# Two-layer decayed attention block with quantized, LoRA and ternary feed-forward weights

A Trainium2 kernel in raw Bass for eight cores, and a series of changes to it. Each change is traced through the code, then its result is given.

The kernel runs two attention layers and their feed-forward parts for one sequence of 2048 tokens on one core. Tokens are handled in 16 chunks of 128 and 4 blocks of 512: each chunk is normalized into a half of `xnat`, transposed on `pe` into one of eight PSUM banks, and copied into `XN`, from which the projections and scores read. Large buffers are reused over time, so `P`, `R[0]` to `R[5]`, `XR` and `xnat` each hold several things in turn. Five instruction queues (`pe`, `dve`, `act`, `pool`, `sp`) run in trace order. Order between them comes from tokens, pairs of a semaphore and a count, that `emit` turns into waits; lists such as `freed`, `nat_free` and `stage_free` keep the tokens of the last users of a buffer.

## The inputs

The reference program's inputs, by name, type and shape, before any split over the cores:

~~~text
L0_attn_x: float32 [8, 2048, 1024]
L0_attn_Wq: float32 [1024, 1024]
L0_attn_Wk: float32 [1024, 1024]
L0_attn_Wv: float32 [1024, 1024]
L0_attn_Wo: float32 [1024, 1024]
L0_attn_Wd: float32 [1, 1024]
L0_attn_bd: float32 [1]
L0_attn_out_scale: float32 [1]
L0_ffn_kernel: float32 [1024, 1024]
L0_ffn_bias: float32 [1024]
L0_ffn_a: float32 [1024, 16]
L0_ffn_b: float32 [16, 1024]
L1_attn_W_write: float32 [1024, 1024]
L1_attn_W_read: float32 [1024, 1024]
L1_attn_decay: float32 []
L1_attn_log_alpha: float32 []
L1_ffn_W1: float32 [4096, 1024]
L1_ffn_b1: float32 [4096]
L1_ffn_W2: float32 [1024, 4096]
L1_ffn_b2: float32 [1024]
~~~

## The kernel

This version passes the check below.

~~~python
import numpy as np
import ml_dtypes
import concourse.bass as bass
import concourse.mybir as mybir
from concourse.bass_utils import run_bass_kernel_spmd
F32 = mybir.dt.float32
BF16 = mybir.dt.bfloat16
FP8 = mybir.dt.float8e4
AF = mybir.ActivationFunctionType
ALU = mybir.AluOpType
AX = mybir.AxisListType
D = 1024
T = 2048
NC8 = 8
NT = 4
TS = 512
NCH = 16
DFF = 4096
NF = 32
CH = 2064
PAD = 16
NEG = -1.0e30
MAGIC = 12582912.0
EPS_LN = 1.0e-5
EPS_BN = 1.0e-5
EPS_LD = 1.0e-8
S_RX, S_CT, S_B1, S_IN = 0, 16, 80, 112
S_N = 128
class Queue:
    def __init__(self, nc, ctx, name):
        cm = nc.semaphore("s_" + name)
        self.sem = cm.__enter__()
        ctx.append(cm)
        self.count = 0
        self.prog = []
    def do(self, fn, *after):
        self.count += 1
        self.prog.append((after, fn, self.sem, 1))
        return (self.sem, self.count)
    def quiet(self, fn, *after):
        self.prog.append((after, fn, None, 0))
    def emit(self, eng):
        seen = {}
        for after, fn, sem, inc in self.prog:
            for tok in after:
                if tok is None:
                    continue
                s, v = tok
                if seen.get(s.name, 0) < v:
                    seen[s.name] = v
                    eng.wait_ge(s, v)
            inst = fn(eng)
            if inst is not None and inc:
                inst.then_inc(sem, inc)
class Chan:
    def __init__(self, nc, ctx, name):
        cm = nc.semaphore("d_" + name)
        self.sem = cm.__enter__()
        ctx.append(cm)
        self.count = 0
    def dma(self, q, dst, src, *after, **kw):
        self.count += 16
        q.prog.append((after, lambda e: e.dma_start(dst, src, **kw), self.sem, 16))
        return (self.sem, self.count)
def build_nc():
    nc = bass.Bass("TRN2", target_bir_lowering=False)
    ctx = []
    def din(name, shape, dt=F32):
        return nc.dram_tensor(name, shape, dt, kind="ExternalInput").ap()
    x_in = din("x", [T, D])
    Wq = din("Wq", [D, D])
    Wk = din("Wk", [D, D])
    Wv = din("Wv", [D, D])
    WoT = din("WoT", [D, D])
    Wd = din("Wd", [1, D])
    kern = din("kern", [D, D])
    b0_in = din("b0", [1, D])
    aT_in = din("aT", [16, D])
    bm_in = din("bm", [16, D])
    Ww = din("Ww", [D, D])
    WrT = din("WrT", [D, D])
    W1T = din("W1T", [D, DFF])
    W2T = din("W2T", [DFF, D])
    b2_in = din("b2", [1, D])
    small_in = din("small", [128, S_N])
    tabF = din("tabF", [128, 2048])
    negT = din("negT", [128, 1024], BF16)
    ident_in = din("ident", [128, 128], BF16)
    out = nc.dram_tensor("out", [T, D], F32, kind="ExternalOutput").ap()
    res_d = nc.dram_tensor("res_d", [T, D], F32, kind="Internal").ap()
    bnc = nc.dram_tensor("bnc", [1, 16], F32, kind="Internal").ap()
    def sb(name, shape, dt):
        cm = nc.sbuf_tensor(name, shape, dt)
        h = cm.__enter__()
        ctx.append(cm)
        return h
    def chan(name):
        return Chan(nc, ctx, name)
    XN = sb("XN", [128, NC8 * CH], BF16)
    V = sb("V", [128, NCH * 1024], BF16)
    R = [sb(f"R{k}", [128, 8192], BF16) for k in range(6)]
    P = sb("P", [128, NCH * 512], BF16)
    XR = sb("XR", [128, 4096], F32)
    ident = sb("identS", [128, 128], BF16)
    MS = sb("MS", [128, 512], F32)
    CV = sb("CV", [128, 512], F32)
    b2r = sb("b2r", [128, 1024], F32)
    xnat = sb("xnat", [128, 2048], BF16)
    small = sb("smallS", [128, S_N], F32)
    col = sb("col", [128, 208], F32)
    A8 = sb("A8", [128, 1024], FP8)
    Rf = [r.ap().bitcast(F32) for r in R]
    R8 = [r.ap().bitcast(FP8) for r in R]
    PF = P.ap().bitcast(F32)
    mask = [Rf[0][:, 512 * k:512 * k + 512] for k in range(3)]
    Bc = Rf[0][:, 1536:2048]
    DT = Rf[0][:, 2048:2560]
    b0r = Rf[0][:, 2560:3584]
    NG = R[0][:, 7168:7680]
    A8b = sb("A8b", [128, 1024], FP8)
    A8s = [A8[:, :], A8b[:, :]]
    wdr = PF[:, 0:1024]
    wdj = P[:, 6144:7168]
    aTs = xnat[0:16, 0:1024]
    bms = xnat[0:16, 1024:2048]
    g_sb = R[1][:, 0:4096]
    slot4 = [Rf[3][:, 1024 * k:1024 * k + 1024] for k in range(4)]
    slot4 += [Rf[4][:, 1024 * k:1024 * k + 1024] for k in range(4)]
    rbuf = [slot4[c % 6] for c in range(NCH)]
    st_slot = [slot4[6], slot4[7], Rf[1][:, 2048:3072], Rf[1][:, 3072:4096]]
    pb = []
    for k in range(8):
        cm = nc.psum_tensor(f"pb{k}", [128, 512], F32)
        pb.append(cm.__enter__())
        ctx.append(cm)
    pbB = [b.ap().bitcast(BF16) for b in pb]
    pe = Queue(nc, ctx, "pe")
    dve = Queue(nc, ctx, "dve")
    act = Queue(nc, ctx, "act")
    pool = Queue(nc, ctx, "pool")
    sp = Queue(nc, ctx, "sp")
    ncol = [0]
    def cols(n=1):
        a = ncol[0]
        ncol[0] += n
        assert ncol[0] <= 208
        return col[:, a:a + n]
    c_eps, c_eld, c_mh = cols(), cols(), cols()
    st = [cols(12) for _ in range(2)]
    mv = [cols(2) for _ in range(3)]
    lnv = [cols() for _ in range(3)]
    rs = [cols() for _ in range(3)]
    r1 = [cols() for _ in range(3)]
    nm = [cols() for _ in range(3)]
    logit = cols(16)
    ldt = cols(16)
    ld = cols(16)
    wsum = small[:, S_CT:S_CT + 64]
    wmx = cols(5)
    wmr = cols()
    r0, s0 = cols(), cols()
    gs, gsr = cols(2), cols(2)
    thr, nthr = cols(2), cols(2)
    eg, gam, lg, alp = cols(), cols(), cols(), cols()
    rx = cols(16)
    osc = small[:, S_IN + 1:S_IN + 2]
    ldb_t = cols(16)
    def ps_ring():
        freed = [None] * 8
        nxt = [0]
        def take():
            b = nxt[0]
            nxt[0] = (b + 1) % 8
            return b
        return freed, take
    freed, take = ps_ring()
    def group(b, pairs, osl=None, before=None, firsts=None):
        n = len(pairs)
        tok = None
        for k, pr in enumerate(pairs):
            lhs, rhs = pr[0], pr[1]
            toks = list(pr[2:])
            if k == 0:
                toks += [freed[b]]
                if before is not None:
                    toks += list(before)
            o = pb[b][:, :] if osl is None else pb[b][:, 0:osl]
            fn = (lambda t, o=o, lhs=lhs, rhs=rhs, f=(k == 0), l=(k == n - 1):
                  t.matmul(o, lhs, rhs, start=f, stop=l))
            if k == n - 1:
                tok = pe.do(fn, *toks)
            else:
                pe.quiet(fn, *toks)
        return tok
    def xn(dc, t0, n):
        a = dc * CH + PAD + t0
        return XN[:, a:a + n]
    def xkey(dc, i):
        a = dc * CH + PAD - 1 + 128 * i
        return XN[:, a:a + 128]
    ch_c = [chan(f"c{k}") for k in range(9)]
    t_small = ch_c[0].dma(act, small[:, :], small_in)
    t_ident = ch_c[1].dma(act, ident[:, :], ident_in)
    dve.quiet(lambda v: v.memset(c_eps, EPS_LN))
    dve.quiet(lambda v: v.memset(c_eld, EPS_LD))
    t_cst = dve.do(lambda v: v.memset(c_mh, -0.5))
    t_z = None
    for dc in range(NC8):
        t_z = dve.do(lambda v, dc=dc: v.memset(XN[:, dc * CH:dc * CH + PAD], 0.0))
    def rows(w, k, n=1):
        if n == 1:
            return bass.AP(w.tensor, k * 128 * D, [[D, 128], [1, D]])
        return bass.AP(w.tensor, k * 128 * D, [[D, 128], [128 * D, n], [1, D]])
    ch_v = [chan(f"wv{k}") for k in range(8)]
    ch_o = [chan(f"wo{k}") for k in range(8)]
    t_v, t_o = [], []
    for k in range(8):
        t_v.append(ch_v[k].dma(pool, R[0][:, k * 1024:(k + 1) * 1024], rows(Wv, k)))
        t_o.append(ch_o[k].dma(pool, R[1][:, k * 1024:(k + 1) * 1024], rows(WoT, k)))
    xr = [XR[:, 1024 * k:1024 * k + 1024] for k in range(4)]
    xna = [xnat[:, 0:1024], xnat[:, 1024:2048]]
    ch_x = [chan(f"x{k}") for k in range(4)]
    ch_ys = [chan(f"ys{k}") for k in range(6)]
    xr_free = [None] * 4
    nat_free = [()] * 2
    st_free = [None] * 2
    seq = [0]
    def ln_stats(buf, *after):
        n = seq[0]
        seq[0] += 1
        a, b = n % 2, n % 3
        ta = dve.do(lambda v: v.bn_stats(st[a][:, 0:6], buf[:, 0:512]), st_free[a], after[0])
        tb = dve.do(lambda v: v.bn_stats(st[a][:, 6:12], buf[:, 512:1024]), after[-1])
        tc = dve.do(lambda v: v.bn_aggr(mv[b], st[a]), ta, tb)
        st_free[a] = tc
        td = act.do(lambda s: s.activation(lnv[b], mv[b][:, 1:2], AF.Ln, bias=c_eps), tc, t_cst)
        te = act.do(lambda s: s.activation(rs[b], lnv[b], AF.Exp, scale=-0.5), td)
        return n, b, tc, te
    def ln_norm(h, buf):
        n, b, tc, te = h
        o = xna[n % 2]
        tok = dve.do(lambda v: v.tensor_scalar(o, buf, mv[b][:, 0:1], rs[b], ALU.subtract, ALU.mult),
                     te, *nat_free[n % 2])
        return tok
    def ln_turn(h, tok):
        n = h[0]
        o = xna[n % 2]
        b = take()
        t = None
        for dc in range(NC8):
            fn = (lambda p, dc=dc: p.transpose(pbB[b][:, dc * 128:(dc + 1) * 128],
                                               o[:, dc * 128:(dc + 1) * 128], ident[:, :]))
            if dc == 0:
                pe.quiet(fn, tok, freed[b], t_ident)
            elif dc < 7:
                pe.quiet(fn)
            else:
                t = pe.do(fn)
        nat_free[n % 2] = (t,)
        return b, t
    XN3 = XN.ap().rearrange("p (a c) -> p a c", a=NC8)
    def ln_land(bt, c, eng):
        b, t = bt
        tok = eng.do(lambda v: (v.copy if eng is act else v.tensor_copy)(
            XN3[:, :, PAD + 128 * c:PAD + 128 * c + 128],
            pbB[b].rearrange("p (a c) -> p a c", a=NC8)), t, t_z)
        freed[b] = tok
        return tok
    Wvo = R[2]
    def ev_act_scale(o, b, scale, tok, *after):
        t = act.do(lambda s: s.activation(o, pb[b][:, :], AF.Copy, scale=scale), tok, *after)
        freed[b] = t
        return t
    def ev_act(o, b, tok, *after, n=512):
        t = act.do(lambda s: s.copy(o, pb[b][:, 0:n]), tok, *after)
        freed[b] = t
        return t
    banks = [take() for _ in range(8)]
    vo_done = [None] * 8
    for k in range(8):
        for dc in range(8):
            fn = (lambda t, k=k, dc=dc: t.matmul(
                pb[banks[dc]][:, :], R[0][:, k * 1024 + dc * 128:k * 1024 + (dc + 1) * 128],
                R[1][:, k * 1024:k * 1024 + 512], start=(k == 0), stop=(k == 7)))
            if k == 7:
                vo_done[dc] = pe.do(fn, t_v[k], t_o[k])
            else:
                pe.quiet(fn, t_v[k], t_o[k])
    wvo_tok = [None] * 16
    for dc in range(8):
        wvo_tok[2 * dc] = ev_act_scale(Wvo[:, dc * 1024:dc * 1024 + 512], banks[dc], osc, vo_done[dc], t_small)
    def vo_second(dc):
        b = take()
        tok = group(b, [(R[0][:, k * 1024 + dc * 128:k * 1024 + (dc + 1) * 128],
                         R[1][:, k * 1024 + 512:k * 1024 + 1024]) for k in range(8)])
        wvo_tok[2 * dc + 1] = ev_act_scale(Wvo[:, dc * 1024 + 512:dc * 1024 + 1024], b, osc, tok)
        return tok
    xn_tok = [None] * NCH
    h0 = [None] * NCH
    nrm = [None] * NCH
    lgt = [None] * NCH
    x_tok = [None] * NCH
    wd_tok = [None]
    def x_load(c):
        gate = t_o[6] if c == 0 else None
        x_tok[c] = ch_x[c % 4].dma(sp, xr[c % 4], bass.AP(x_in.tensor, c * 128 * D, [[D, 128], [1, D]]),
                                   xr_free[c % 4], gate)
    def ln0_a(c):
        h0[c] = ln_stats(xr[c % 4], x_tok[c])
    def ln0_b(c):
        nrm[c] = ln_norm(h0[c], xr[c % 4])
        xr_free[c % 4] = nrm[c]
        o = xna[h0[c][0] % 2]
        lgt[c] = dve.do(lambda v: v.scalar_tensor_tensor(
            wdj, o, 1.0, wdr, ALU.mult, ALU.mult, accum_out=logit[:, c:c + 1]),
            wd_tok[0], nrm[c], lgt[c - 1] if c else None)
        if c + 4 < NCH:
            x_load(c + 4)
    def ln0_c(c):
        bt = ln_turn(h0[c], nrm[c])
        nat_free[h0[c][0] % 2] += (lgt[c],)
        xn_tok[c] = ln_land(bt, c, act)
    for c in range(4):
        x_load(c)
    wd_tok[0] = ch_c[2].dma(sp, wdr, bass.AP(Wd.tensor, 0, [[0, 128], [1, D]]))
    ch_w = [chan(f"w{k}") for k in range(8)]
    t_ww, t_wr, t_q, t_k = [], [], [], []
    for k in range(2):
        t_ww.append(ch_w[k].dma(pool, R[3][:, k * 4096:(k + 1) * 4096], rows(Ww, 4 * k, 4), x_tok[3]))
        t_wr.append(ch_w[2 + k].dma(pool, R[4][:, k * 4096:(k + 1) * 4096], rows(WrT, 4 * k, 4)))
    t_vo2 = None
    for dc in range(8):
        t_vo2 = vo_second(dc)
        if dc == 1:
            ln0_a(0)
        if dc == 2:
            ln0_a(1)
            ln0_b(0)
        if dc == 3:
            ln0_a(2)
            ln0_b(1)
        if dc == 5:
            ln0_c(0)
        if dc == 6:
            ln0_a(3)
            ln0_b(2)
    ln0_c(1)
    vtok = [[None, None] for _ in range(NCH)]
    def vproj(c, W, wt):
        for hf in range(2):
            b = take()
            prs = []
            for dc in range(NC8):
                prs.append((xn(dc, 128 * c, 128), W[:, dc * 1024 + hf * 512:dc * 1024 + hf * 512 + 512],
                            wt[2 * dc + hf]) + ((xn_tok[c],) if dc == 0 else ()))
            tok = group(b, prs)
            vtok[c][hf] = ev_act(V[:, c * 1024 + hf * 512:c * 1024 + hf * 512 + 512], b, tok)
        return tok
    for c in range(NCH):
        if c + 4 < NCH:
            ln0_a(c + 4)
        if c + 3 < NCH:
            ln0_b(c + 3)
        if c + 2 < NCH:
            ln0_c(c + 2)
        t_vp = vproj(c, Wvo, wvo_tok)
    for k in range(2):
        t_q.append(ch_w[4 + k].dma(pool, R[0][:, k * 4096:(k + 1) * 4096], rows(Wq, 4 * k, 4), t_vo2))
        t_k.append(ch_w[6 + k].dma(pool, R[1][:, k * 4096:(k + 1) * 4096], rows(Wk, 4 * k, 4)))
    t_a = ch_c[4].dma(pool, aTs, aT_in, *nat_free[0])
    t_b = ch_c[5].dma(pool, bms, bm_in, *nat_free[1])
    t1 = act.do(lambda s: s.activation(eg, small[:, S_IN + 2:S_IN + 3], AF.Exp, scale=-1.0), t_small)
    t_al = act.do(lambda s: s.activation(alp, small[:, S_IN + 3:S_IN + 4], AF.Exp))
    t1 = dve.do(lambda v: v.tensor_scalar_add(gam, eg, 1.0), t1)
    t1 = dve.do(lambda v: v.reciprocal(gam, gam), t1)
    t_lg = act.do(lambda s: s.activation(lg, gam, AF.Ln), t1)
    t_rx = act.do(lambda s: s.activation(rx, small[:, S_RX:S_RX + 16], AF.Exp, scale=lg), t_lg)
    t1 = dve.do(lambda v: v.tensor_scalar(ldt, logit, small[:, S_IN:S_IN + 1], None, ALU.add), lgt[15])
    t1 = act.do(lambda s: s.activation(ldt, ldt, AF.Exp, scale=-1.0), t1)
    t1 = dve.do(lambda v: v.tensor_scalar_add(ldt, ldt, 1.0), t1)
    t1 = dve.do(lambda v: v.reciprocal(ldt, ldt), t1)
    t_ld = act.do(lambda s: s.activation(ld, ldt, AF.Ln, bias=c_eld), t1, t_cst)
    t_ldb = [None] * NT
    ldb_c = [ldb_t, logit, ldt]
    def ldb(j, i):
        return ldb_c[j][:, i:i + 1]
    for j in range(3):
        t_ldb[j] = dve.do(lambda v, j=j: v.tensor_tensor(
            ldb_c[j], ld, small[:, S_CT + 16 * j:S_CT + 16 * j + 16], ALU.mult), t_ld, t_small)
    Wp = XR.ap().bitcast(BF16)
    wp_tok = [None] * 16
    for dc in range(8):
        for hf in range(2):
            b = take()
            t_wm = group(b, [(R[3][:, k * 1024 + dc * 128:k * 1024 + (dc + 1) * 128],
                              R[4][:, k * 1024 + hf * 512:k * 1024 + hf * 512 + 512],
                              t_ww[k // 4], t_wr[k // 4]) for k in range(8)])
            wp_tok[2 * dc + hf] = ev_act_scale(
                Wp[:, dc * 1024 + hf * 512:dc * 1024 + hf * 512 + 512], b, alp, t_wm, t_al, *nrm[12:])
    G = R[5]
    g_tok = [None] * 16
    t_gm = None
    for dc in range(8):
        for hf in range(2):
            b = take()
            t_gm = group(b, [(R[0][:, k * 1024 + dc * 128:k * 1024 + (dc + 1) * 128],
                              R[1][:, k * 1024 + hf * 512:k * 1024 + hf * 512 + 512],
                              t_q[k // 4], t_k[k // 4]) for k in range(8)])
            g_tok[2 * dc + hf] = ev_act_scale(
                G[:, dc * 1024 + hf * 512:dc * 1024 + hf * 512 + 512], b, 1.0 / 32.0, t_gm)
    kqf = [Rf[3][:, 0:2048], Rf[3][:, 2048:4096], Rf[4][:, 0:2048], Rf[4][:, 2048:4096]]
    ch_kn = [chan(f"kn{k}") for k in range(4)]
    ch_t = [chan(f"t{k}") for k in range(3)]
    ngm = A8.ap().bitcast(BF16)
    t_b2 = ch_c[3].dma(sp, b2r[:, :], bass.AP(b2_in.tensor, 0, [[0, 128], [1, D]]))
    t_m1 = ch_c[6].dma(sp, MS[:, :], tabF[:, 1024:1536])
    t_c1 = ch_c[7].dma(sp, CV[:, :], tabF[:, 1536:2048])
    t_n1 = ch_c[8].dma(sp, ngm, negT[:, 512:1024])
    t_kn = []
    for k in range(4):
        t_kn.append(ch_kn[k].dma(sp, kqf[k], rows(kern, 2 * k, 2), t_wm))
    t_tab = ch_t[0].dma(sp, Rf[0][:, 1536:2560], tabF[:, 0:1024], t_gm)
    t_ng = ch_t[1].dma(sp, NG, negT[:, 0:512])
    t_b0 = ch_t[2].dma(sp, b0r, bass.AP(b0_in.tensor, 0, [[0, 128], [1, D]]))
    for k in range(4):
        t1 = dve.do(lambda v, k=k: v.reduce_max(wmx[:, k:k + 1], kqf[k], axis=AX.X,
                                                apply_absolute_value=True), t_kn[k])
    t1 = dve.do(lambda v: v.reduce_max(wmx[:, 4:5], wmx[:, 0:4], axis=AX.X), t1)
    t1 = pool.do(lambda g: g.tensor_reduce(wmr[0:1, :], wmx[:, 4:5], axis=AX.C, op=ALU.max), t1)
    ch_bn = chan("bn")
    t1 = ch_bn.dma(pool, bnc[0:1, 0:1], wmr[0:1, :], t1)
    t1 = ch_bn.dma(pool, wmr, bass.AP(bnc.tensor, 0, [[0, 128], [1, 1]]), t1)
    t1 = dve.do(lambda v: v.tensor_scalar_mul(s0, wmr, 1.0 / 7.0), t1)
    t_r0 = dve.do(lambda v: v.reciprocal(r0, s0), t1)
    t_kq = []
    for k in range(4):
        t1 = dve.do(lambda v, k=k: v.tensor_scalar(kqf[k], kqf[k], r0, MAGIC, ALU.mult, ALU.add), t_r0)
        t_kq.append(dve.do(lambda v, k=k: v.tensor_scalar(kqf[k], kqf[k], -MAGIC, s0, ALU.add, ALU.mult), t1))
    Wf = R[2]
    wf_tok = [None] * 16
    def lora(dc, hf):
        b = take()
        tok = pe.do(lambda t: t.matmul(pb[b][:, :], aTs[:, dc * 128:(dc + 1) * 128],
                                       bms[:, hf * 512:hf * 512 + 512], start=True, stop=True),
                    t_a, t_b, freed[b])
        nat_free[0] = nat_free[1] = (tok,)
        src = kqf[dc // 2][:, (dc % 2) * 1024 + hf * 512:(dc % 2) * 1024 + hf * 512 + 512]
        t = dve.do(lambda v: v.tensor_tensor(Wf[:, dc * 1024 + hf * 512:dc * 1024 + hf * 512 + 512],
                                             pb[b][:, :], src, ALU.add), tok, t_kq[dc // 2], t_vp)
        freed[b] = t
        wf_tok[2 * dc + hf] = t
    gt = [None] * 8
    def gproj(j):
        for ec in range(8):
            b = take()
            prs = [(G[:, dc * 1024 + ec * 128:dc * 1024 + (ec + 1) * 128], xn(dc, TS * j, TS),
                    g_tok[2 * dc + ec // 4]) for dc in range(8)]
            prs[0] = prs[0] + tuple(xn_tok[4 * j:4 * j + 4])
            tok = group(b, prs)
            gt[ec] = ev_act(g_sb[:, ec * 512:(ec + 1) * 512], b, tok, t_gm)
            yield ec, tok
    ch_st = [chan(f"st{k}") for k in range(4)]
    st_used = [None] * 4
    st_n = [0]
    st_land = [None] * 64
    def stat_load(u):
        k = u % 4
        if u < 32:
            dc, q = divmod(u, 4)
            src = bass.AP(W1T.tensor, 128 * dc * DFF + q * 1024, [[DFF, 128], [1, 1024]])
        else:
            src = rows(W2T, u - 32)
        fr = st_used[k] if u >= 4 else wf_tok[15]
        st_land[u] = ch_st[k].dma(sp, st_slot[k], src, fr)
    def stat_unit(n=1):
        for _ in range(n):
            u = st_n[0]
            if u >= 64:
                return
            st_n[0] += 1
            k = u % 4
            st_used[k] = act.do(lambda s, k=k, u=u: s.activation(
                st_slot[k], st_slot[k], AF.Abs, accum_out=wsum[:, u:u + 1]), st_land[u], t_ldb[2])
            if u + 4 < 64:
                stat_load(u + 4)
    t_thr = [None]
    ch_bt = chan("bt")
    def thr_sums():
        dve.quiet(lambda v: v.reduce_sum(gs[:, 0:1], wsum[:, 0:32], axis=AX.X), st_used[3])
        tb = dve.do(lambda v: v.reduce_sum(gs[:, 1:2], wsum[:, 32:64], axis=AX.X))
        t1 = pool.do(lambda g: g.tensor_reduce(gsr[0:1, :], gs, axis=AX.C, op=ALU.add), tb)
        t1 = ch_bt.dma(sp, bnc[0:1, 2:4], gsr[0:1, :], t1)
        t_thr[0] = ch_bt.dma(sp, gsr, bass.AP(bnc.tensor, 2, [[0, 128], [1, 2]]), t1)
    def thr_scale():
        t1 = pool.do(lambda g: g.tensor_scalar(gsr, gsr, 1.0 / (DFF * D), EPS_BN, ALU.mult, ALU.add), t_thr[0])
        pool.quiet(lambda g: g.tensor_scalar(thr, gsr, 0.5, None, ALU.mult), t1)
        t_thr[0] = pool.do(lambda g: g.tensor_scalar(nthr, gsr, -0.5, None, ALU.mult))
    mk_free = [None] * 3
    mk_tok = {}
    p_tok = [None] * NCH
    sgrp = [(j, i) for j in range(NT) for i in range(4 * j, NCH)]
    def mask_make(n):
        if n >= len(sgrp):
            return
        j, i = sgrp[n]
        k = i - 4 * j
        m = n % 3
        if k < 4:
            w = 128 * (k + 1)
            u0 = 384 - 128 * k
            t1 = dve.do(lambda v: v.scalar_tensor_tensor(
                mask[m][:, 0:w], DT[:, u0:u0 + w], ld[:, i:i + 1], NG[:, u0:u0 + w], ALU.mult, ALU.add),
                t_ld, t_tab, t_ng, mk_free[m])
            mk_tok[n] = act.do(lambda s: s.activation(mask[m][:, 0:w], mask[m][:, 0:w], AF.Exp), t1)
        else:
            mk_tok[n] = act.do(lambda s: s.activation(
                mask[m], Bc, AF.Exp, bias=ldb(j, i), scale=ld[:, i:i + 1]), t_ldb[j], t_tab, mk_free[m])
    def scores0(j):
        for i in range(4 * j, NCH):
            n = sgrp.index((j, i))
            k = i - 4 * j
            w = 128 * (k + 1) if k < 4 else 512
            m = n % 3
            b = take()
            tok = group(b, [(xn(ec, 128 * i, 128), g_sb[:, ec * 512:ec * 512 + w], gt[ec], xn_tok[i])
                            for ec in range(8)], osl=w)
            mask_make(n + 2)
            t3 = dve.do(lambda v, i=i, b=b, m=m, w=w: v.tensor_tensor(
                P[:, i * 512:i * 512 + w], pb[b][:, 0:w], mask[m][:, 0:w], ALU.mult), tok, mk_tok[n])
            mk_free[m] = t3
            freed[b] = t3
            p_tok[i] = t3
            yield k
    xb_tok = [None] * NCH
    xl_tok = [None] * NCH
    y_tok = [None] * NCH
    b2_tok = [None] * NCH
    ch_xp = [chan(f"xp{k}") for k in range(6)]
    def resid_load(c):
        fr = wf_tok[15] if c < 6 else y_tok[c - 6]
        xl_tok[c] = ch_xp[c % 6].dma(pool, rbuf[c], bass.AP(x_in.tensor, c * 128 * D, [[D, 128], [1, D]]), fr)
    def resid_bias(c):
        xb_tok[c] = pool.do(lambda g: g.tensor_add(rbuf[c], rbuf[c], b0r), xl_tok[c], t_b0)
    ln1_open = []
    def out0(c):
        bs = [take(), take()]
        m = c % 4
        n_s = NCH - c
        seqs = []
        for hf in range(2):
            for d in range(8):
                seqs.append((hf, xn(d, 128 * c, 128), Wf[:, d * 1024 + hf * 512:d * 1024 + hf * 512 + 512],
                             (wf_tok[2 * d + hf],)))
            for i in range(c, NCH):
                seqs.append((hf, P[:, i * 512 + 128 * m:i * 512 + 128 * m + 128],
                             V[:, i * 1024 + hf * 512:i * 1024 + hf * 512 + 512], (p_tok[i], vtok[i][hf])))
        tot = 8 + n_s
        cnt = [0, 0]
        toks = [None, None]
        for hf, lhs, rhs, af in seqs:
            f, l = cnt[hf] == 0, cnt[hf] == tot - 1
            cnt[hf] += 1
            af = af + ((freed[bs[hf]],) if f else ())
            fn = (lambda t, hf=hf, lhs=lhs, rhs=rhs, f=f, l=l:
                  t.matmul(pb[bs[hf]][:, :], lhs, rhs, start=f, stop=l))
            if l:
                toks[hf] = pe.do(fn, *af)
            else:
                pe.quiet(fn, *af)
        buf = rbuf[c]
        te = []
        for hf in range(2):
            t = dve.do(lambda v, hf=hf: v.tensor_tensor(
                buf[:, hf * 512:hf * 512 + 512], pb[bs[hf]][:, :], buf[:, hf * 512:hf * 512 + 512], ALU.add),
                toks[hf], xb_tok[c])
            freed[bs[hf]] = t
            te.append(t)
        h = ln_stats(buf, te[0], te[1])
        b = h[1]
        ta = dve.do(lambda v: v.tensor_scalar_add(r1[b], rs[b], 1.0), h[3])
        tb = dve.do(lambda v: v.tensor_scalar(nm[b], mv[b][:, 0:1], rs[b], -1.0, ALU.mult, ALU.mult))
        tn = ln_norm(h, buf)
        tr = act.do(lambda s: s.activation(buf, buf, AF.Identity, bias=nm[b], scale=r1[b]), tn, tb)
        b2_tok[c] = pool.do(lambda g: g.tensor_add(buf, buf, b2r[:, :]), tr, t_b2)
        ln1_open.append((c, h, tn))
        return toks[1]
    def turn1():
        c, h, tn = ln1_open.pop(0)
        bt = ln_turn(h, tn)
        xn_tok[c] = ln_land(bt, c, dve)
    def scores1(j):
        for i in range(4 * j + 4):
            k = i - 4 * j
            off = 128 * k if k > 0 else 0
            n = TS - off
            b = take()
            prs = [(xkey(ec, i), xn(ec, TS * j + off, n)) for ec in range(8)]
            prs[0] = prs[0] + (xn_tok[i], t_z) + tuple(xn_tok[4 * j:4 * j + 4])
            tok = group(b, prs, osl=n)
            a = i * 512
            if k >= 0:
                t = dve.do(lambda v, b=b, a=a, off=off, n=n: v.tensor_tensor(
                    P[:, a + off:a + 512], pb[b][:, 0:n], MS[:, 0:n], ALU.mult), tok, t_ms)
            else:
                t = dve.do(lambda v, b=b, a=a, k=k: v.scalar_tensor_tensor(
                    P[:, a:a + 512], pb[b][:, :], rx[:, -k - 1:-k], CV[:, :], ALU.mult, ALU.mult),
                    tok, t_rx, t_cv)
            freed[b] = t
            p_tok[i] = t
            yield i
    def pv1(c):
        m = c % 4
        buf = rbuf[c]
        for hf in range(2):
            b = take()
            tok = group(b, [(P[:, i * 512 + 128 * m:i * 512 + 128 * m + 128],
                             V[:, i * 1024 + hf * 512:i * 1024 + hf * 512 + 512], p_tok[i], vtok[i][hf])
                            for i in range(c + 1)])
            t = dve.do(lambda v, hf=hf, b=b: v.tensor_tensor(
                buf[:, hf * 512:hf * 512 + 512], pb[b][:, :], buf[:, hf * 512:hf * 512 + 512], ALU.add),
                tok, b2_tok[c])
            freed[b] = t
        y_tok[c] = ch_ys[c % 6].dma(pool, bass.AP(res_d.tensor, c * 128 * D, [[D, 128], [1, D]]), buf, t)
    xrs = [XR[:, 1024 * k:1024 * k + 1024] for k in range(4)]
    stage = st_slot + xrs
    ch_g = [chan(f"g{k}") for k in range(8)]
    stage_free = [None] * 8
    order = [0, 1, 2, 3] * 8 + [0, 1, 4, 5, 6, 7] * 6
    q_n = [0]
    q_a = [None, None]
    w1_tok = [None] * 4
    w2_tok = [None] * NF
    def w1q(fb, dc, f0, n):
        a = (fb % 2) * 8192 + dc * 1024 + f0
        return R8[5 if fb < 2 else 2][:, a:a + n]
    def w2q(fc, c0, n):
        a = (fc % 16) * 1024 + c0
        return R8[fc // 16][:, a:a + n]
    def quant_unit(*after):
        u = q_n[0]
        if u >= 64:
            return
        q_n[0] += 1
        s = order[u]
        if u < 32:
            fb, dc = divmod(u, 8)
            src = bass.AP(W1T.tensor, 128 * dc * DFF + fb * 1024, [[DFF, 128], [1, 1024]])
            dst = w1q(fb, dc, 0, 1024)
            e = 0
        else:
            fc = u - 32
            src = rows(W2T, fc)
            dst = w2q(fc, 0, 1024)
            e = 1
        t = ch_g[s].dma(sp, stage[s], src, stage_free[s])
        a = u % 2
        ta = dve.do(lambda v: v.tensor_scalar(A8s[a], stage[s], nthr[:, e:e + 1], None, ALU.is_lt, saturate=False),
                    t, q_a[a], t_thr[0])
        return (u, s, a, e, dst, ta)
    def quant_land(hq, *after):
        u, s, a, e, dst, ta = hq
        tb = dve.do(lambda v: v.scalar_tensor_tensor(
            dst, stage[s], thr[:, e:e + 1], A8s[a], ALU.is_gt, ALU.subtract, saturate=False), ta, *after)
        q_a[a] = tb
        stage_free[s] = tb
        if u < 32:
            w1_tok[u // 8] = tb
        else:
            w2_tok[u - 32] = tb
    q_open = []
    def quant(n, *after):
        for _ in range(n):
            hq = quant_unit()
            if hq is not None:
                q_open.append(hq)
            while len(q_open) > (1 if hq is not None else 0):
                quant_land(q_open.pop(0), *after)
    t_o0 = [None] * NCH
    mask_make(0)
    mask_make(1)
    for ec, t_g in gproj(0):
        pass
    t1 = dve.do(lambda v: v.scalar_tensor_tensor(MS[:, :], MS[:, :], lg, ngm, ALU.mult, ALU.add),
                t_lg, t_m1, t_n1)
    t_ms = act.do(lambda s: s.activation(MS[:, :], MS[:, :], AF.Exp), t1)
    t_cv = act.do(lambda s: s.activation(CV[:, :], CV[:, :], AF.Exp, scale=lg), t_c1)
    for j in range(NT):
        for k in scores0(j):
            if j == 0 and 6 <= k < 14:
                lora(k - 6, 0)
                lora(k - 6, 1)
            if j > 0 and k % 2 == 1:
                stat_unit()
        if j == 0:
            for u in range(4):
                stat_load(u)
            for c in range(6):
                resid_load(c)
            for c in range(4):
                resid_bias(c)
        for m in range(4):
            c = 4 * j + m
            t_o0[c] = out0(c)
            if m > 0:
                turn1()
            if m == 0 and j > 0 and j < 3:
                resid_load(c + 4)
                resid_load(c + 5)
            if m == 2 and j < 3:
                resid_bias(4 * j + 4)
                resid_bias(4 * j + 5)
            stat_unit(3)
            if c == 9:
                thr_sums()
        if j + 1 < NT:
            for ec, t_g in gproj(j + 1):
                if ec % 2 == 1:
                    stat_unit()
            turn1()
        if j == 2:
            thr_scale()
            for k in range(4):
                stage_free[k] = st_used[k]
        t_v1 = None
        for m in range(4):
            if j == 3 and m == 2:
                turn1()
            t_v1 = vproj(4 * j + m, Wp, wp_tok)
            stat_unit()
            if j == 2:
                quant(1, t_g)
            if j == 3:
                quant(2, t_o0[15])
        for i in scores1(j):
            if i % 2 == 1:
                stat_unit()
                if j == 2:
                    quant(1, t_g)
                if j == 3:
                    for k in range(4):
                        stage_free[4 + k] = stage_free[4 + k] or t_v1
                    quant(1, t_o0[15])
        for m in range(4):
            c = 4 * j + m
            pv1(c)
            stat_unit()
            if j == 2:
                quant(2 if m < 2 else 1, t_g)
            if j == 3:
                quant(3, t_o0[15])
            if m in (1, 2) and j < 3:
                resid_load(c + 5)
            if m == 3 and j < 3:
                resid_bias(4 * j + 6)
                resid_bias(4 * j + 7)
    def hid(fc):
        return V[:, fc * 512:fc * 512 + 512]
    h_tok = [None] * NF
    def ffn1(j, fc):
        fb, f0 = fc // 8, (fc % 8) * 128
        b = take()
        prs = [(w1q(fb, dc, f0, 128), xn(dc, TS * j, TS)) for dc in range(8)]
        prs[0] = prs[0] + (w1_tok[fb],)
        tok = group(b, prs)
        t = act.do(lambda s: s.activation(hid(fc), pb[b][:, :], AF.Relu,
                                          bias=small[:, S_B1 + fc:S_B1 + fc + 1]), tok)
        freed[b] = t
        h_tok[fc] = t
    r_tok = [None] * NCH
    ch_out = [chan(f"out{k}") for k in range(6)]
    ch_yl = [chan(f"yl{k}") for k in range(6)]
    out_tok = [None] * NCH
    def res_load(c):
        fr = out_tok[c - 6] if c >= 6 else None
        r_tok[c] = ch_yl[c % 6].dma(sp, rbuf[c], bass.AP(res_d.tensor, c * 128 * D, [[D, 128], [1, D]]),
                                    fr, y_tok[c], *(y_tok[10:] if c < 6 else ()))
    def out1(c):
        m = c % 4
        buf = rbuf[c]
        for hf in range(2):
            b = take()
            tok = group(b, [(hid(fc)[:, 128 * m:128 * m + 128], w2q(fc, hf * 512, 512),
                             h_tok[fc], w2_tok[fc]) for fc in range(NF)])
            t = dve.do(lambda v, hf=hf, b=b: v.tensor_tensor(
                buf[:, hf * 512:hf * 512 + 512], pb[b][:, :], buf[:, hf * 512:hf * 512 + 512], ALU.add),
                tok, r_tok[c])
            freed[b] = t
        out_tok[c] = ch_out[c % 6].dma(sp, bass.AP(out.tensor, c * 128 * D, [[D, 128], [1, D]]), buf, t)
    for j in range(NT):
        for fc in range(NF):
            ffn1(j, fc)
            if j == 0 and fc == 0:
                quant(21)
                for c in range(6):
                    res_load(c)
        for m in range(4):
            c = 4 * j + m
            out1(c)
            if c + 6 < NCH:
                res_load(c + 6)
    sp.prog.append((tuple(out_tok[10:]), lambda e: None, None, 0))
    with nc.Block() as blk:
        @blk.tensor
        def _(t):
            pe.emit(t)
        @blk.vector
        def _(v):
            dve.emit(v)
        @blk.scalar
        def _(s):
            act.emit(s)
        @blk.gpsimd
        def _(g):
            pool.emit(g)
        @blk.sync
        def _(s):
            sp.emit(s)
    for cm in reversed(ctx):
        cm.__exit__(None, None, None)
    return nc
def _tables():
    f = np.float32
    p = np.arange(128)[:, None]
    u = np.arange(512)[None, :]
    tab = np.empty((128, 2048), dtype=f)
    tab[:, 0:512] = p - u
    tab[:, 512:1024] = np.maximum(p - (u - 384) - 1, 0)
    tab[:, 1024:1536] = np.maximum(u - 1 - p, 0)
    tab[:, 1536:2048] = u + 0 * p
    neg = np.empty((128, 1024), dtype=f)
    neg[:, 0:512] = np.where(p - (u - 384) - 1 >= 0, 0.0, NEG)
    neg[:, 512:1024] = np.where(u > p, 0.0, NEG)
    small = np.zeros((128, S_N), dtype=f)
    for m in range(16):
        small[:, S_RX + m] = 128 * (m + 1) - 1 - np.arange(128)
    for j in range(4):
        for i in range(16):
            small[:, S_CT + 16 * j + i] = 128 * i - 512 * j - 1
    return tab, neg.astype(ml_dtypes.bfloat16), small
def kernel(L0_attn_x, L0_attn_Wq, L0_attn_Wk, L0_attn_Wv, L0_attn_Wo,
           L0_attn_Wd, L0_attn_bd, L0_attn_out_scale, L0_ffn_kernel,
           L0_ffn_bias, L0_ffn_a, L0_ffn_b, L1_attn_W_write, L1_attn_W_read,
           L1_attn_decay, L1_attn_log_alpha, L1_ffn_W1, L1_ffn_b1, L1_ffn_W2,
           L1_ffn_b2):
    f = np.float32
    def c(x):
        return np.ascontiguousarray(np.asarray(x, dtype=f))
    x = c(L0_attn_x)
    tab, neg, small = _tables()
    small[:, S_B1:S_B1 + 32] = np.asarray(L1_ffn_b1, dtype=f).reshape(32, 128).T
    for k, v in enumerate((L0_attn_bd, L0_attn_out_scale, L1_attn_decay, L1_attn_log_alpha)):
        small[:, S_IN + k] = np.asarray(v, dtype=f).reshape(-1)[0]
    shared = {
        "Wq": c(L0_attn_Wq),
        "Wk": c(L0_attn_Wk),
        "Wv": c(L0_attn_Wv),
        "WoT": c(np.asarray(L0_attn_Wo).T),
        "Wd": c(np.asarray(L0_attn_Wd).reshape(1, D)),
        "kern": c(L0_ffn_kernel),
        "b0": c(np.asarray(L0_ffn_bias).reshape(1, D)),
        "aT": c(np.asarray(L0_ffn_a).T),
        "bm": c(L0_ffn_b),
        "Ww": c(L1_attn_W_write),
        "WrT": c(np.asarray(L1_attn_W_read).T),
        "W1T": c(np.asarray(L1_ffn_W1).T),
        "W2T": c(np.asarray(L1_ffn_W2).T),
        "b2": c(np.asarray(L1_ffn_b2).reshape(1, D)),
        "small": small,
        "tabF": tab,
        "negT": neg,
        "ident": np.eye(128, dtype=f).astype(ml_dtypes.bfloat16),
    }
    n = x.shape[0]
    in_maps = []
    for ci in range(n):
        m = dict(shared)
        m["x"] = np.ascontiguousarray(x[ci])
        in_maps.append(m)
    nc = build_nc()
    res = run_bass_kernel_spmd(nc, in_maps, core_ids=list(range(n)))
    out = np.stack([np.asarray(r["out"]) for r in res.results], axis=0)
    return out.astype(np.float32)
~~~

## The check

Each version is built for the chip and then run in the instruction-level simulator with its race detector on. The run must end, and the outputs must be finite and agree with the reference within bounds. A version can fail by a data race (a PSUM bank conflict among them), a semaphore race, a deadlock, NaN or inf, wrong values, a read of memory that it has not written, or a refusal by the build. The simulator fills memory that was never written with NaN and refuses most reads of bytes that still belong to an earlier tile.

## Change 1, to the kernel above

~~~diff
--- before.py
+++ after.py
@@ -121,8 +121,8 @@
     A8s = [A8[:, :], A8b[:, :]]
     wdr = PF[:, 0:1024]
     wdj = P[:, 6144:7168]
-    aTs = xnat[0:16, 0:1024]
-    bms = xnat[0:16, 1024:2048]
+    aTs = P[0:16, 2048:3072]
+    bms = P[0:16, 3072:4096]
     g_sb = R[1][:, 0:4096]
     slot4 = [Rf[3][:, 1024 * k:1024 * k + 1024] for k in range(4)]
     slot4 += [Rf[4][:, 1024 * k:1024 * k + 1024] for k in range(4)]
@@ -367,8 +367,8 @@
     for k in range(2):
         t_q.append(ch_w[4 + k].dma(pool, R[0][:, k * 4096:(k + 1) * 4096], rows(Wq, 4 * k, 4), t_vo2))
         t_k.append(ch_w[6 + k].dma(pool, R[1][:, k * 4096:(k + 1) * 4096], rows(Wk, 4 * k, 4)))
-    t_a = ch_c[4].dma(pool, aTs, aT_in, *nat_free[0])
-    t_b = ch_c[5].dma(pool, bms, bm_in, *nat_free[1])
+    t_a = ch_c[4].dma(pool, aTs, aT_in)
+    t_b = ch_c[5].dma(pool, bms, bm_in)
     t1 = act.do(lambda s: s.activation(eg, small[:, S_IN + 2:S_IN + 3], AF.Exp, scale=-1.0), t_small)
     t_al = act.do(lambda s: s.activation(alp, small[:, S_IN + 3:S_IN + 4], AF.Exp))
     t1 = dve.do(lambda v: v.tensor_scalar_add(gam, eg, 1.0), t1)
@@ -443,7 +443,6 @@
         tok = pe.do(lambda t: t.matmul(pb[b][:, :], aTs[:, dc * 128:(dc + 1) * 128],
                                        bms[:, hf * 512:hf * 512 + 512], start=True, stop=True),
                     t_a, t_b, freed[b])
-        nat_free[0] = nat_free[1] = (tok,)
         src = kqf[dc // 2][:, (dc % 2) * 1024 + hf * 512:(dc % 2) * 1024 + hf * 512 + 512]
         t = dve.do(lambda v: v.tensor_tensor(Wf[:, dc * 1024 + hf * 512:dc * 1024 + hf * 512 + 512],
                                              pb[b][:, :], src, ALU.add), tok, t_kq[dc // 2], t_vp)
~~~

The change places `aTs` and `bms` in columns 2048 to 4095 of `P` instead of `xnat`, and drops the `nat_free` waits and update that went with the old place. Two things are to be checked: whether those columns of `P` hold the loaded data until the last `lora` matmul has read them, and whether `nat_free` still covers every reader of `xnat` before `out0` normalizes into it.

`aTs` is now columns 2048 to 3071 of `P` and `bms` columns 3072 to 4095. `wdr` covers columns 0 to 2047 and `wdj` 6144 to 7167, so the loads land on free bytes. `scores0(0)` then writes `P[:, i * 512:i * 512 + w]`: i = 4 takes 2048 to 2559, and i = 5 to 7 reach 4095. The i = 4 multiply on `dve` waits for `tok` of its own score group and for `mk_tok[n]`. `lora(0, 0)` and `lora(0, 1)` are traced at k = 6, so they are the 17th and 18th matmuls on `pe` after that group. The multiply and their reads of the same columns are unordered, which is a race.

Later calls lose their data outright. Group i = 8 takes the bank of group i = 4 and waits on its multiply through `freed[b]`, so `lora(2, 0)`, queued behind it, reads columns 2304 to 2431 after scores replaced them.

For `xnat`, `nat_free` holds the transposes and `lgt[c]` of chunks 14 and 15, and the `ln_norm` calls n = 16 and 17 wait on them. That place holds.

Verdict: it fails with a data race.

Result: the version failed with a data race.

~~~text
RaceCondition: Single-core race (core 0)
WRITE(P) without proper synchronization with prior op READ(P) which is PE instruction #890, but this WRITE is only synchronized with PE instructions through #872.
Prior Instruction I-1062 :  PE Matmult out=[dt.float32@pb0_set:[[512, 128], [1, 512]]] in=[dt.bfloat16@P_set+3584:[[8192, 16], [1, 512]], dt.bfloat16@P_set+2048:[[8192, 16], [1, 128]]] start_tensor_calc=True stop_tensor_calc=True tile_size=(32, 128) tile_position=(0, 0)  update:S[s_pe]++1
Current Instruction I-5722 : DVE TensorTensor out=[dt.bfloat16@P_set+2048:[[8192, 128], [1, 512]]] in=[dt.float32@pb4_set:[[512, 128], [1, 512]], dt.float32@R0_set+512:[[4096, 128], [1, 512]]] op=AluOpType.mult  update:S[s_dve]++1
~~~

## Change 2, to the kernel above

~~~diff
--- before.py
+++ after.py
@@ -339,12 +339,9 @@
         if dc == 3:
             ln0_a(2)
             ln0_b(1)
-        if dc == 5:
-            ln0_c(0)
         if dc == 6:
             ln0_a(3)
             ln0_b(2)
-    ln0_c(1)
     vtok = [[None, None] for _ in range(NCH)]
     def vproj(c, W, wt):
         for hf in range(2):
@@ -357,6 +354,7 @@
             vtok[c][hf] = ev_act(V[:, c * 1024 + hf * 512:c * 1024 + hf * 512 + 512], b, tok)
         return tok
     for c in range(NCH):
+        ln0_c(c)
         if c + 4 < NCH:
             ln0_a(c + 4)
         if c + 3 < NCH:
~~~

The change takes `ln0_c(0)` and `ln0_c(1)` out of the stretch around the `vo_second` loop, and runs each `ln0_c(c)` at the top of its own `vproj` iteration. Two things are to be checked: whether each `vproj(c)` is traced with `xn_tok[c]` already set, and whether every `ln0_b` finds in `nat_free` the transposes that last read its half of `xnat`.

For c = 0 and 1 the call at the loop top sets `xn_tok[c]` before `vproj` uses it. For c from 2 on, the kept `ln0_c(c + 2)` sets it two iterations earlier and the new call sets it again. The first place holds.

`xna[n % 2]` gives chunks 0 and 2 the same half, `xnat[:, 0:1024]`. `ln0_b(2)` is traced at `dc == 6`, and its `ln_norm` waits on `te` and `*nat_free[n % 2]`. `ln_turn` fills that entry, and for chunk 0 it now runs in the later `vproj` loop, so the tuple is still `()`. `te` of chunk 2 stands on `act` just behind the copy that empties the bank of `vo_second(3)`. Chunk 0's transposes stand on `pe` behind `vo_second(4)` to `vo_second(7)`, 32 matmuls further. The write of chunk 2 and those reads are unordered: a race on `xnat`.

`ln0_b(3)` meets the same empty entry in the other half, and the repeated `ln0_c(2)` reads a half already given to chunk 4. Both are traced after `ln0_b(2)`, which is met first.

Verdict: it fails with a data race.

Result: the version failed with a data race.

~~~text
RaceCondition: Single-core race (core 0)
WRITE(xnat) without proper synchronization with prior op READ(xnat) which is PE instruction #129, but this WRITE is only synchronized with PE instructions through #96.
Prior Instruction I-201 :  PE Matmult out=[dt.bfloat16@pb0_set:[[1024, 128], [1, 128]]] in=[dt.bfloat16@identS_set:[[128, 128], [1, 128]], dt.bfloat16@xnat_set:[[2048, 128], [1, 128]]] start_tensor_calc=True stop_tensor_calc=True is_transpose=True tile_size=(128, 128) tile_position=(0, 0) 
[cut]
~~~

## Change 3, to the kernel above

~~~diff
--- before.py
+++ after.py
@@ -367,8 +367,8 @@
     for k in range(2):
         t_q.append(ch_w[4 + k].dma(pool, R[0][:, k * 4096:(k + 1) * 4096], rows(Wq, 4 * k, 4), t_vo2))
         t_k.append(ch_w[6 + k].dma(pool, R[1][:, k * 4096:(k + 1) * 4096], rows(Wk, 4 * k, 4)))
-    t_a = ch_c[4].dma(pool, aTs, aT_in, *nat_free[0])
-    t_b = ch_c[5].dma(pool, bms, bm_in, *nat_free[1])
+    t_a = ch_c[4].dma(pool, aTs, aT_in)
+    t_b = ch_c[5].dma(pool, bms, bm_in)
     t1 = act.do(lambda s: s.activation(eg, small[:, S_IN + 2:S_IN + 3], AF.Exp, scale=-1.0), t_small)
     t_al = act.do(lambda s: s.activation(alp, small[:, S_IN + 3:S_IN + 4], AF.Exp))
     t1 = dve.do(lambda v: v.tensor_scalar_add(gam, eg, 1.0), t1)
~~~

The change issues the loads of `aTs` and `bms` without the `nat_free[0]` and `nat_free[1]` tokens. Two things are to be checked: whether the remaining waits on the `pool` queue place both loads after the last layer-0 reads and writes of `xnat`, and whether the first layer-1 `ln_norm` into each half of `xnat` waits for the `lora` matmuls that read it.

Two gates stand on `pool` ahead of the loads: `x_tok[3]` on the first `t_ww` load and `t_vo2` on the first `t_q` load. `t_vo2` is the last matmul of `vo_second(7)`. Earlier on `pe` are chunk 0's transposes, traced at `dc == 5`, which waited for `nrm[0]`. So `nrm[0]` is the newest `dve` work on `xnat` that the gates cover.

Fifteen more chunks pass through `xnat`. For chunk 2, `ln_norm` writes `xnat[:, 0:1024]` and the `scalar_tensor_tensor` of `lgt[2]` reads it. The `aTs` load writes partitions 0 to 15 of those columns with no token for either, so it races with that read, and `nrm[14]` can later overwrite the loaded `aTs`. The `bms` load has the same fault in the other half; it is queued behind the `aTs` load.

On the layer-1 side, every `lora` call stores its token in both entries, ending with `lora(7, 1)`. `ln_norm` n = 16 and n = 17 wait on it, and matmuls complete in program order, as the Trainium skill's TensorE page states. That place holds.

Verdict: it fails with a data race.

Result: the version failed with a data race.

~~~text
RaceCondition: Single-core race (core 0)
WRITE(xnat) without proper synchronization with prior op READ(xnat) which is DVE instruction #29, but this WRITE is only synchronized with DVE instructions through #18. The current op is SDMA packets on SWDGE queue 0 (qPoolDynamic) engines 0,1,2,3,4,5,6,7,8,9,10,11,12,13,14,15 (#24 on engine 0).
Prior Instruction I-5519 : DVE TensorScalarPtr out=[dt.bfloat16@P_set+6144:[[8192, 128], [1, 1024]], dt.float32@col_set+47:[[208, 128], [1, 1]]] in=[dt.bfloat16@xnat_set:[[2048, 128], [1, 1024]], 1, dt.float32@P_set:[[4096, 128], [1, 1024]]] op0=AluOpType.mult reverse0=False op1=AluOpType.mult reverse1=False apply_transpose=False is_tensor_scalar_addr=False is_scalar_tensor_tensor=True is_tensor_tensor_scan=False negate_second_output=False  update:S[s_dve]++1
[cut]
~~~

## Change 4, to the kernel above

~~~diff
--- before.py
+++ after.py
@@ -587,7 +587,7 @@
     def turn1():
         c, h, tn = ln1_open.pop(0)
         bt = ln_turn(h, tn)
-        xn_tok[c] = ln_land(bt, c, dve)
+        xn_tok[c] = ln_land(bt, c, act if c == 15 else dve)
     def scores1(j):
         for i in range(4 * j + 4):
             k = i - 4 * j
~~~

The change moves the copy of chunk 15's layer-1 transposes from PSUM into `XN` from the `dve` queue to the `act` queue. Two things are to be checked: whether every later matmul that reads chunk 15 of `XN` is ordered behind the new `act` token, and whether `act` reaches that copy without first waiting on work that itself needs it.

In the last block `turn1()` for chunk 15 is traced at `m == 2`, ahead of `vproj(14)` and `vproj(15)`. It stores the `act` token in `xn_tok[15]` and in `freed[b]`. `vproj(15)` puts `xn_tok[c]` on its `dc == 0` pair, and every group of `scores1(3)` adds `xn_tok[12]` to `xn_tok[15]`. `ffn1` carries `w1_tok[fb]` and `freed[b]` but no `xn_tok`; it follows `vproj(15)` on `pe`, whose matmuls start in program order. The older readers of the chunk, up to `scores0(3)` and `out0(15)`, precede the transposes on `pe`, and the copy waits on the last transpose through `t`. The first place holds.

Ahead of the copy on `act` in this block are the mask exponentials, the `Ln`, `Exp` and `Identity` steps of `out0(12)` to `out0(15)`, and four `ev_act` copies of `vproj(12)` and `vproj(13)`. `stat_unit` spent its 64 units by the end of `scores0(2)`. Each of these waits on tokens traced earlier, and those two projections need `xn_tok[12]` and `xn_tok[13]`. The transposes need `tn`, `freed[b]` and `t_ident`, also traced earlier, so no circle of waits forms.

Verdict: it passes the check.

Result: the version passed the check.

## Change 5, to the kernel above

~~~diff
--- before.py
+++ after.py
@@ -730,7 +730,7 @@
             if j == 2:
                 quant(1, t_g)
             if j == 3:
-                quant(2, t_o0[15])
+                quant(1 + m // 2, t_o0[15])
         for i in scores1(j):
             if i % 2 == 1:
                 stat_unit()
~~~

The change makes the `quant` calls in the last block's `vproj` loop ask for one, one, two and two units instead of two each. Two things are to be checked: whether `stage_free[4:8]` hold `t_v1` before `order` reaches the `XR` slots, and whether all 64 units are issued and `q_open` is emptied by the end of `quant(21)`.

Slots 4 to 7 are the quarters of `XR`, where `Wp` lives, and `order` first names one at u = 34. Block j = 2 asks for 4 units in its `vproj` loop, 6 in `scores1(2)` and 6 beside `pv1`, which makes 16. The last block's `vproj` loop now adds 1 + 1 + 2 + 2, reaching 22. The first odd i of `scores1(3)` sets `stage_free[4 + k]` to `t_v1`, the token of `vproj(15)`, before it asks for unit 22. The first place holds.

`scores1(3)` then asks for 8 and the four `pv1` steps for 12, reaching 42. `quant(21)` issues units 42 to 62, which makes 63 of 64 in all. A turn that issues a unit keeps one in `q_open`, so unit 62 is issued but not landed, and unit 63 is not issued.

`w2_tok[30]` and `w2_tok[31]` stay `None`, which `emit` skips. `w2q(30, ...)` and `w2q(31, ...)` are bytes 14336 to 16383 of `R[1]`, the upper half of `stage[3]`, where unit 31 left fp32 values of `W1T`. `out1` multiplies these bytes as FP8 weights, and byte patterns that encode NaN enter the sums.

Verdict: it produces NaN or inf.

Result: the version produced NaN or inf.

~~~text
NonfiniteError: R1 has 1997 nan elements, 3.04718017578125%
~~~

## Change 6, to the kernel above

~~~diff
--- before.py
+++ after.py
@@ -344,7 +344,6 @@
         if dc == 6:
             ln0_a(3)
             ln0_b(2)
-    ln0_c(1)
     vtok = [[None, None] for _ in range(NCH)]
     def vproj(c, W, wt):
         for hf in range(2):
@@ -361,8 +360,6 @@
             ln0_a(c + 4)
         if c + 3 < NCH:
             ln0_b(c + 3)
-        if c + 2 < NCH:
-            ln0_c(c + 2)
         t_vp = vproj(c, Wvo, wvo_tok)
     for k in range(2):
         t_q.append(ch_w[4 + k].dma(pool, R[0][:, k * 4096:(k + 1) * 4096], rows(Wq, 4 * k, 4), t_vo2))
~~~

The change deletes the call `ln0_c(1)` and the calls `ln0_c(c + 2)` in the `vproj` loop, keeping `ln0_c(0)`. Two things are to be checked: whether every chunk of `XN` is written and its `xn_tok[c]` set before `vproj(c)` reads it, and whether `nat_free` orders each `ln0_b` and the loads of `aTs` and `bms` behind the last readers of `xnat`.

In layer 0 the columns behind the padding of `XN` are written by `ln_land`, called from `ln0_c`, and `ln0_c(0)` is the one call left. The memsets cover `XN[:, dc * CH:dc * CH + PAD]`, 16 columns per `dc`. `vproj(1)` reads `xn(dc, 128, 128)`, columns 144 to 271 of each 2064-column strip. `xn_tok[1]` is still `None`, and `emit` skips it, so the matmul goes ahead on bytes of `XN` that were never written. A chip would project whatever was left there.

`nat_free[0]` keeps chunk 0's transposes and `lgt[0]`, and `nat_free[1]` stays `()`. Each `ln0_b(c)` is still safe: the remaining readers are the `lgt` steps on `dve`, and `lgt[c - 1]`, queued ahead of `nrm[c]`, waits on `lgt[c - 2]`. The loads of `aTs` and `bms` are not ordered behind `lgt[14]` and `lgt[15]`, a second fault.

The unwritten read comes first. It follows `vo_second(7)` on `pe` after the 16 matmuls of `vproj(0)`, while the loads stand on `pool` behind four weight loads of 2 MiB that themselves wait for `vo_second(7)`.

Verdict: it reads memory that it has not written, or goes out of bounds.

Result: the version read memory that it had not written, or went out of bounds.

~~~text
RuntimeError: Attempt to read data for sbuf tensor XN (id: 6) accessed memory that's uninitialized
~~~
